# A change to a kernel

A Trainium2 kernel in raw Bass. Each change is traced through the code before it is run; then its result is given, and at the end why.

## The inputs

From the reference program:

~~~python
kernel_name = 'mk_flamingo_gated_d4_seqx_r8_97fbf6'
~~~

The reference program's inputs, by name, type and shape:

~~~text
x: float32 [2, 512, 128]
ctx_1024: float32 [2, 77, 128]
mask_1x1xSxS2_bk1: bool [1, 1, 512, 77]
mask_BxSx1_ik1: int32 [2, 512, 1]
g_xattn: float32 [4]
g_ffn: float32 [4]
L0_xattn_Wq: float32 [128, 128]
L0_xattn_Wk: float32 [128, 128]
L0_xattn_Wv: float32 [128, 128]
L0_xattn_Wp: float32 [128, 128]
L0_xattn_bp: float32 [128]
L0_xattn_lq1: float32 [4]
L0_xattn_lk1: float32 [4]
L0_xattn_lq2: float32 [4]
L0_xattn_lk2: float32 [4]
L0_xattn_subln_w: float32 [8]
L0_ffn_router_w: float32 [128, 8]
L0_ffn_w1: float32 [8, 128, 512]
L0_ffn_w2: float32 [8, 512, 128]
L1_xattn_Wq: float32 [128, 128]
L1_xattn_bq: float32 [128]
L1_xattn_Wk: float32 [128, 128]
L1_xattn_bk: float32 [128]
L1_xattn_Wv: float32 [128, 128]
L1_xattn_bv: float32 [128]
L1_xattn_Wo: float32 [128, 128]
L1_xattn_bo: float32 [128]
L1_ffn_W_r: float32 [128, 128]
L1_ffn_W_k: float32 [128, 128]
L1_ffn_W_v: float32 [128, 128]
L1_ffn_mu_r: float32 [128]
L1_ffn_mu_k: float32 [128]
L2_xattn_Wq: float32 [128, 128]
L2_xattn_bq: float32 [128]
L2_xattn_Wk: float32 [128, 128]
L2_xattn_bk: float32 [128]
L2_xattn_Wv: float32 [128, 128]
L2_xattn_bv: float32 [128]
L2_xattn_Wo: float32 [128, 128]
L2_xattn_bo: float32 [128]
L2_ffn_router_w: float32 [8, 128]
L2_ffn_router_bias: float32 [8]
L2_ffn_sw1: float32 [128, 256]
L2_ffn_sw3: float32 [128, 256]
L2_ffn_sw2: float32 [256, 128]
L2_ffn_ew1: float32 [8, 128, 128]
L2_ffn_ew2: float32 [8, 128, 128]
L3_xattn_Wq: float32 [128, 128]
L3_xattn_bq: float32 [128]
L3_xattn_Wk: float32 [128, 128]
L3_xattn_bk: float32 [128]
L3_xattn_Wv: float32 [128, 128]
L3_xattn_bv: float32 [128]
L3_xattn_Wo: float32 [128, 128]
L3_xattn_bo: float32 [128]
L3_ffn_mosa_router_w: float32 [128, 8]
L3_ffn_mosa_wqkv: float32 [128, 8, 192]
L3_ffn_mosa_wo: float32 [512, 128]
L3_ffn_dense_wqkv: float32 [128, 8, 192]
L3_ffn_dense_wo: float32 [512, 128]
~~~

## The kernel

This version passes the check below. Parts that the changes do not touch are left out, as marked.

~~~python
from contextlib import ExitStack
import numpy as np
import concourse.bass as bass
from concourse import mybir
F32 = mybir.dt.float32
I32 = mybir.dt.int32
U8 = mybir.dt.uint8
ALU = mybir.AluOpType
ACT = mybir.ActivationFunctionType
AX = mybir.AxisListType
D = 128
B = 2
# ... lines 13 to 15 left out
TB = T // 128
SK = 77
# ... lines 18 to 20 left out
EPS = 1e-5
# ... lines 22 to 24 left out
ATTN = [dict(layer=0, nsub=4, nh=8, qd=32, mrow=32, scale=0.5),
        dict(layer=2, nsub=2, nh=8, qd=64, mrow=64, scale=8 ** -0.5),
        dict(layer=3, nsub=2, nh=4, qd=64, mrow=64, scale=128 ** -0.5)]
# ... lines 28 to 33 stand in the diff
SEL = T // 8
FIRST_SPARSE = 4
SPARSE = [(0, "columns"), (0, "ranks")]
# ... lines 37 to 45 left out
def signals(c):
    units = B * c["nsub"]
    parts = units * len(c["chunks"])
    first = B if c["layer"] == 0 else 0
    return dict(q_zeroed=1, keys=1, k_placed=1, values=B, v_placed=B, query=B if c["layer"] == 0 else units, q_placed=units,
                k_built=units, scores=units * TB, max_taken=units * TB, max_rows=units, max_placed=units,
                shifted=parts, probs=parts, weighed=parts, p_masked=parts if c["layer"] == 2 else 0, o_taken=units,
                dens=B, recs=B, rec_bcast=B * c["nsub"] // 2, normed=first, att_raw=first, att_sq=first, rms_ms=first, rms_eps=first, rms_r=first,
                rms_wide=first, rms_bcast=first, att_done=B, projected=B, y_placed=B)
POOL_SET = dict(ones=11, iota=12, keep=14, mask3=15, slots=19, last=24)
def before(a, name):
    return sum(signals(c)[name] for c in ATTN[:a])
def columns(*widths):
    at, out = 0, {}
    for name, w in widths:
        out[name] = (at, at + w)
        at += w
    out["_"] = at
    return out
CONST = columns(("ident", 128), ("center", 128), ("tri", 128), ("ones", 128), ("mean", 1),
                ("head8", 16), ("head8mean", 16), ("block8", 128), ("firstw", 64), ("slot0", 64),
                ("slotid", 8), ("vmask8", 320), ("vmask16", 192), ("vone8", 40), ("vone16", 12),
                ("kmask4", 8), ("kmask8", 8), ("kmask16", 4))
CONST3 = columns(("causal", 128), ("ropec", 512), ("ropes", 512), ("tab", 256), ("iota64", 64))
COLS = columns(("g", 8), ("lq1", 4), ("lk1", 4), ("lq2", 4), ("lk2", 4), ("subln", 1), ("bp", 1),
               ("bo1", 1), ("bo2", 1), ("bo3", 1), ("bq1", 1), ("mur", 1), ("muk", 1),
               ("bq2", 2), ("bk2", 2), ("bq3", 2), ("bk3", 2), ("rbias", 64))
ROWS = columns(("bk1", 128), ("bv1", 128), ("bv2", 128), ("bv3", 128))
def constants():
    c = np.zeros((128, CONST["_"]), np.float32)
# ... lines 76 to 82 left out
    put("ones", np.ones((128, 128)))
    put("mean", np.full((128, 1), 1.0 / D))
# ... lines 85 to 122 left out
def build(nc, A, out):
    with ExitStack() as ctx:
        sems = {}
        def S(name):
            if name not in sems:
                sems[name] = ctx.enter_context(nc.semaphore(name))
            return sems[name]
        def sb(name, shape, dt=F32):
            return ctx.enter_context(nc.sbuf_tensor(name, shape, dt))
        PS = ctx.enter_context(nc.psum_tensor("PS", [128, 8, 512], F32))
# ... lines 133 to 137 left out
        ctxr = sb("ctxr", [128, B, 8 * SK])
        ctxf = ctxr[:].rearrange("p b k -> p (b k)")
        wa = sb("wa", [128, 4, 4, 128])
        wa0, wa1, wa2, wa3 = (wa[:, n] for n in range(4))
# ... lines 142 to 159 left out
        def C(name, p=128):
            lo, hi = CONST[name]
            return cst[0:p, lo:hi]
# ... lines 163 to 168 left out
        def R(name):
            lo, hi = ROWS[name]
            return rows[0:1, lo:hi]
# ... lines 172 to 176 left out
        mhalf = sb("mhalf", [128, 64])
# ... lines 178 to 181 left out
        kT = sb("kT", [64, 4, B * SK])
        keys = sb("keys", [128, 8 * 8 * SK])
        half_ = 4 * 8 * SK
        KA = [keys[:, :].rearrange("p (b s k) -> p b s k", b=B, s=4),
# ... lines 186 to 189 left out
        VA = [va8, va8, sb("va16", [128, B, 2, 3, 68])]
        PTB = sb("PTB", [128, 8, T])
        QA = PTB[:].rearrange("p (b s) t -> p b s t", b=B)
# ... lines 193 to 201 left out
        rms = sb("rms", [128, B, 64])
        rmsr = sb("rmsr", [128, B, TB, 16])
# ... lines 204 to 242 left out
        loads = [[("xT", x[:]), ("const", cst[:])],
# ... lines 244 to 249 left out
                 [("wa3", wa3), ("minus2", keys[64:68, half_:half_ + 16 * SK])],
                 [("const3", cst3[:]), ("wd", wd[:]), ("wod", wod[:]), ("wom", wom[:])],
                 [("wm", wm[:])]]
        lot = {name: n for n, group in enumerate(loads) for name, _ in group}
        @block.sync
        def _(sp):
            for n, group in enumerate(loads):
                if n == lot["wm"]:
                    sp.wait_ge(S("x_ready"), 2 * 6)
                if n == lot["minus1"]:
                    sp.wait_ge(S("x_ready"), 2)
                for name, dst in group:
                    if name == "minus0":
                        sp.wait_ge(S("pool_set"), 1)
                    shape, src = dst.shape, A[name]
                    if len(shape) == 3:
                        src = src.rearrange("p (a b) -> p a b", a=shape[1])
                    elif len(shape) == 4:
                        src = src.rearrange("p (a b c) -> p a b c", a=shape[1], b=shape[2])
                    sp.dma_start(dst, src).then_inc(S(f"loaded_{n}"), 16)
            for b in range(B):
                sp.wait_ge(S("x_ready"), 2 * 8 + b + 1 - 2)
                sp.dma_start(out[:, b * T:(b + 1) * T], x[:, b * T:(b + 1) * T]).then_inc(S("stored"), 16)
            sp.wait_ge(S("stored"), 16 * B)
        def arrived(eng, *names):
            for n in sorted({lot[name] for name in names}):
                eng.wait_ge(S(f"loaded_{n}"), 16 * len(loads[n]))
# ... lines 277 to 285 left out
        def _(pe):
            def mm(o, l, r, start=True, stop=True):
                return nc.tensor.matmul(o, l, r, start=start, stop=stop, skip_group_check=True)
            def layernorm(i):
                for b in range(B):
                    k = 2 * i + b + 1
                    if i == 0:
                        if b == 0:
                            arrived(pe, "xT", "const")
                    else:
                        pe.wait_ge(S("x_ready"), k - 2)
                    mm(PS[:, 2 * b, :], C("center"), xb[b]).then_inc(S("ln_centered"), 1)
                for b in range(B):
                    k = 2 * i + b + 1
                    pe.wait_ge(S("ln_act"), 2 * k - 1)
                    for t in range(TB):
                        last = mm(PS[:, 2 * b + 1, t:t + 1], sq[:, b, t * 128:(t + 1) * 128], C("mean"))
                    last.then_inc(S("ln_var"), 1)
                for b in range(B):
                    k = 2 * i + b + 1
                    pe.wait_ge(S("ln_rstd"), k)
                    for t in range(TB):
# ... lines 308 to 332 stand in the diff
                    pe.wait_ge(S("ln_h"), 2 * i + b + 1)
                    if a == 0:
                        mm(PS[:, 4 + b, :], w[:, 0, :], h[b]).then_inc(s_("query"), 1)
                    else:
                        if b == 1:
                            pe.wait_ge(s_("v_placed"), before(a, "v_placed") + 2)
                        for s in range(nsub):
                            mm(PS[0:qd, 4 + 2 * b + s, :], w[:, 0, s * qd:(s + 1) * qd], h[b]).then_inc(s_("query"), 1)
                units = [(b, s) for b in range(B) for s in range(nsub)]
                arrived(pe, f"minus{a}")
                pe.wait_ge(S("pool_set"), POOL_SET["ones"])
                pe.wait_ge(s_("q_zeroed"), before(a, "q_zeroed") + 1)
                def scores(u):
                    b, s = units[u]
                    if s == 0:
                        pe.wait_ge(s_("k_built"), before(a, "k_built") + nsub * (b + 1))
                        pe.wait_ge(s_("q_placed"), before(a, "q_placed") + nsub * (b + 1))
                    for t in range(TB):
# ... lines 351 to 353 left out
                        for j in range(c["rows"] // 308):
                            last = mm(PS[:, 2 * (n % 2) + j, 0:308], QA[:, b, s, t * 128:(t + 1) * 128],
                                      KA[a][:, b, s, j * 308:(j + 1) * 308])
                        last.then_inc(s_("scores"), 1)
                def maxima(u):
                    b, s = units[u]
                    pe.wait_ge(s_("max_taken"), before(a, "max_taken") + TB * (u + 1))
                    if u == 0:
                        pe.wait_ge(s_("q_placed"), before(a, "q_placed") + nsub * B)
                    for name, n in cleared(u):
                        pe.wait_ge(s_(name), before(a, name) + n)
                    for t in range(TB):
                        last = nc.tensor.transpose(PS[0:nh, 7, t * 128:(t + 1) * 128], mx[:, b, s, t, 0:nh], ident)
                    last.then_inc(s_("max_rows"), 1)
# ... lines 368 to 374 stand in the diff
                    nc_ = len(chunks)
                    pe.wait_ge(s_("max_placed"), before(a, "max_placed") + u + 1)
                    def pv(j):
                        g = u * nc_ + j
                        m = chunks[j][1]
# ... lines 380 to 382 left out
                        last = mm(PS[0:64 + nh, 6, :], VA[a][0:m, b, s % 2, j, :], PT[0:m, g % 4, :],
                                  start=(j == 0), stop=(j == nc_ - 1))
                        last.then_inc(s_("weighed"), 1)
                    for j, (c0, m) in enumerate(chunks):
# ... lines 387 to 389 left out
                        mm(PS[0:m, 4 + g % 2, :], KA[a][:, b, s, c0:c0 + m],
                           QA[:, b, s, :]).then_inc(s_("shifted"), 1)
# ... lines 392 to 396 left out
                            step()
                    pv(nc_ - 1)
# ... lines 399 to 404 stand in the diff
                        for s in range(nsub):
                            at = t * 32 + s * nh
                            last = nc.tensor.transpose(PS[:, 7, at:at + nh], den[0:nh, s, t * 128:(t + 1) * 128],
                                                       ident[0:nh, 0:nh])
                    last.then_inc(s_("dens"), 1)
                def spread(b, z):
                    if z == 0:
                        pe.wait_ge(s_("recs"), before(a, "recs") + b + 1)
# ... lines 413 to 422 left out
                def mean_squares(b):
                    pe.wait_ge(s_("att_sq"), before(a, "att_sq") + b + 1)
                    for t in range(TB):
                        last = mm(PS[:, 7, t * 16:(t + 1) * 16], sq[:, b, t * 128:(t + 1) * 128], C("head8mean"))
# ... lines 427 to 434 left out
                def project(b):
                    pe.wait_ge(s_("att_done"), before(a, "att_done") + b + 1)
                    mm(PS[:, 7, :], w[:, 3, :], att[:, b, :]).then_inc(s_("projected"), 1)
                def ending(b):
                    yield lambda: dens(b)
                    yield lambda: spread(b, 0)
# ... lines 441 to 446 stand in the diff
                def step():
                    if todo:
                        todo.pop(0)()
                scores(0)
                maxima(0)
                for u in range(len(units)):
# ... lines 453 to 456 left out
                    if units[u][1] == nsub - 1:
                        todo += ending(units[u][0])
                while todo:
                    step()
                pe.wait_ge(s_("y_placed"), before(a, "y_placed") + B)
            def moe():
                layernorm(1)
                arrived(pe, "rw0")
                for b in range(B):
                    pe.wait_ge(S("ln_h"), 2 + b + 1)
                    for t in range(TB):
                        n = b * TB + t
# ... lines 469 to 484 stand in the diff
                last.then_inc(S("moe_slots"), 1)
                for t in range(NT):
                    last = nc.tensor.transpose(PS[:, 6 + t // 4, (t % 4) * 128:(t % 4) * 128 + 128],
# ... lines 488 to 493 stand in the diff
                    if e >= 2:
                        pe.wait_ge(S("moe_gelu"), e - 1)
# ... lines 496 to 507 left out
                def combine(e):
# ... lines 509 to 515 left out
                for e in range(E):
                    if e + 1 < E:
                        up(e + 1)
                    if e >= 1:
                        combine(e - 1)
                    down(e)
                combine(E - 1)
            def linear():
                arrived(pe, "rows", "wa1")
                for b in range(B):
                    for j, bias in ((1, "bk1"), (2, "bv1")):
                        o = PS[0:SK, 4, (j - 1) * 256 + b * 128:(j - 1) * 256 + b * 128 + 128]
                        mm(o, ctxr[:, b, 0:SK], wa1[:, j, :], stop=False)
                        last = mm(o, C("ones", 1)[:, 0:SK], R(bias), start=False)
                last.then_inc(S("lin_kv"), 1)
                layernorm(2)
                pe.wait_ge(S("lin_kf"), 1)
                for b in range(B):
                    mm(PS[:, 5, b * 128:(b + 1) * 128], kf[:, b, :], vs[:, b, :])
                    last = mm(PS[:, 5, 256 + b * 16:256 + b * 16 + 16], kf[:, b, :], C("ones", SK)[:, 0:16])
# ... lines 536 to 605 left out
            def final_layer():
# ... lines 607 to 619 left out
                def values(n):
# ... lines 621 to 652 left out
                def weigh(u, k):
# ... lines 654 to 659 left out
                    at = hd // 2 * 192 + hd % 2 * 64
# ... lines 661 to 673 left out
                def sparse(b, s):
                    if s is None:
                        return
                    if (b, s) == (1, "gather"):
                        pe.wait_ge(S("x_ready"), 2 * 7 + 1)
# ... lines 679 to 741 left out
                for n in range(TB):
# ... lines 743 to 746 left out
                    values(n)
# ... lines 748 to 753 left out
                values(4)
                pe.wait_ge(S("sp_htok"), 2)
                values(5)
                scores(0)
                for n in (6, 7):
                    pe.wait_ge(S("d_v_placed"), n - 1)
                    values(n)
                pe.wait_ge(S("pool_set"), POOL_SET["slots"])
                maxima(0)
                for u in range(NU):
# ... lines 764 to 772 left out
                    if u == FIRST_SPARSE:
                        arrived(pe, "wm", "wod", "wom")
# ... lines 775 to 788 left out
                        spread(r - 1)
                    sparse(*slot(u, 2))
                pe.wait_ge(S("d_normed"), NU // 2 - 1)
# ... lines 792 to 804 stand in the diff
            A_ = nc.scalar.activation
            def layernorm(i):
                for b in range(B):
# ... lines 808 to 826 stand in the diff
                    for s in range(nsub):
                        if a == 0:
                            act.wait_ge(s_("query"), before(a, "query") + b + 1)
                            nc.scalar.copy(QA[0:qd, b, s, :],
                                           PS[s * qd:(s + 1) * qd, 4 + b, :]).then_inc(s_("q_placed"), 1)
                        else:
                            act.wait_ge(s_("query"), before(a, "query") + nsub * b + s + 1)
                            A_(QA[0:qd, b, s, :], PS[0:qd, 4 + 2 * b + s, :], ACT.Identity,
                               bias=V(qbias, qd, s)).then_inc(s_("q_placed"), 1)
                units = [(b, s) for b in range(B) for s in range(nsub)]
                chunks = c["chunks"]
                def place(u):
                    b, s = units[u]
                    act.wait_ge(s_("max_rows"), before(a, "max_rows") + u + 1)
                    nc.scalar.copy(QA[mr:mr + nh, b, s, :], PS[0:nh, 7, :]).then_inc(s_("max_placed"), 1)
# ... lines 842 to 847 stand in the diff
                todo = []
                def step():
                    if todo:
                        todo.pop(0)()
                nothing = lambda: None
                place(0)
                for u, (b, s) in enumerate(units):
                    for j, (c0, m) in enumerate(chunks):
                        g = u * len(chunks) + j
# ... lines 857 to 859 left out
                        A_(PT[0:m, g % 4, :], PS[0:m, 4 + g % 2, :], ACT.Exp,
                           scale=c["scale"]).then_inc(s_("probs"), 1)
# ... lines 862 to 864 left out
                            step()
                    if len(chunks) == 3:
# ... lines 867 to 873 stand in the diff
                    step()
            def moe():
                layernorm(1)
                for b in range(B):
                    act.wait_ge(S("moe_logits"), b + 1)
                    nc.scalar.copy(htok[:, b * TB:(b + 1) * TB, :],
# ... lines 880 to 885 stand in the diff
                act.wait_ge(S("moe_slots"), 2)
                for k in range(2):
                    nc.scalar.copy(gateb[:, k * 512:(k + 1) * 512], PS[:, 6 + k, :]).then_inc(S("moe_bcopied"), 1)
                for e in range(E):
# ... lines 890 to 892 left out
                    A_(hid[:, e % 2, :], PS[:, 4 + e % 2, :], ACT.Gelu_apprx_tanh).then_inc(S("moe_gelu"), 1)
            def linear():
                layernorm(2)
# ... lines 896 to 898 left out
                for b in range(B):
                    act.wait_ge(S("lin_proj"), b + 1)
                    act.wait_ge(S("lin_att"), b + 1)
                    A_(yb[:, b, :], PS[:, 6 + b, :], ACT.Identity, bias=V("bo1")).then_inc(S("lin_y"), 1)
            def rwkv():
                layernorm(3)
                for b in range(B):
                    act.wait_ge(S("mix_up"), 2 * b + 1)
                    A_(yb[:, b, :], PS[:, 4 + 2 * b, :], ACT.Sigmoid).then_inc(S("mix_act"), 1)
                    act.wait_ge(S("mix_up"), 2 * b + 2)
                    A_(PTB[:, b, :], PS[:, 5 + 2 * b, :], ACT.Relu).then_inc(S("mix_act"), 1)
            def experts():
                layernorm(5)
                act.wait_ge(S("ex_logits"), 1)
                A_(rt[:, 0, :], PS[:, 6, 0:64], ACT.Sigmoid).then_inc(S("ex_sig"), 1)
                for n in range(20):
# ... lines 915 to 922 left out
                    A_(PTB[:, 4 + n % 4, :], PS[:, 2 + n % 2, :],
                       ACT.Silu if n < 4 else ACT.Gelu).then_inc(S("ex_act"), 1)
            def final_layer():
                layernorm(7)
# ... lines 927 to 939 left out
                def values(n):
# ... lines 941 to 948 left out
                def sparse(b, s):
# ... lines 950 to 958 left out
                    elif s == "swapped":
                        act.wait_ge(S("sp_product"), made(b, s))
                        A_(sps[:, 0, :], PS[64:128, 7, 0:8], ACT.Exp, scale=-1.0).then_inc(S("sp_gate"), 1)
                    elif s == "scores":
                        act.wait_ge(S("sp_diff"), b + 1)
                        A_(spp, sdiff, ACT.Exp, scale=HP ** -0.5).then_inc(S("sp_p"), 1)
# ... lines 965 to 969 left out
                for n in range(TB):
                    values(n)
# ... lines 972 to 974 left out
                for n in range(TB, NT):
                    values(n)
                act.wait_ge(S("pool_set"), POOL_SET["slots"])
                max_row(0)
                for u in range(NU):
                    r, z = divmod(u, 2)
                    for k in range(4):
# ... lines 982 to 985 left out
                        A_(PTB[:, g % 4, k * 128:512], PS[:, 4 + g % 2, k * 128:512], ACT.Exp,
                           scale=HP ** -0.5).then_inc(S("d_probs"), 1)
# ... lines 988 to 1002 left out
                    sparse(*slot(u, 2))
            arrived(act, "cols")
# ... lines 1005 to 1017 stand in the diff
            link = Chain(dve, "dve_own")
            v = nc.vector
            def layernorm(i):
                for b in range(B):
                    dve.wait_ge(S("ln_var"), 2 * i + b + 1)
                    v.tensor_scalar(veps[:, b, :], PS[:, 2 * b + 1, 0:TB], EPS, None, ALU.add).then_inc(S("ln_veps"), 1)
                for b in range(B):
                    k = 2 * i + b + 1
                    dve.wait_ge(S("ln_bcast"), k)
                    dve.wait_ge(S("ln_act"), 2 * k)
                    v.tensor_tensor(h[b], xc[:, b, :], PS[:, 2 * b + 1, :], ALU.mult).then_inc(S("ln_h"), 1)
            def widen(dst, src, width):
                n = src.shape[2]
                return v.tensor_copy(dst.rearrange("p (t n w) -> p t n w", t=TB, n=n),
                                     src.unsqueeze(3).to_broadcast([128, TB, n, width]))
# ... lines 1033 to 1057 stand in the diff
                    b, s = units[u]
                    for t in range(TB):
                        n = TB * u + t
                        dve.wait_ge(s_("scores"), before(a, "scores") + n + 1)
                        nb = c["rows"] // 308
                        src = PS[:, 2 * (n % 2):2 * (n % 2) + nb, 0:308].rearrange("p j (h k) -> p j h k", k=SK)
                        if a == 1:
                            dst = sm[:, n % 2, :].rearrange("p (j h k) -> p j h k", j=2, k=SK)
                            for j in range(2):
                                ins = v.tensor_tensor(dst[:, j], src[:, j],
                                                      mbias[:, t, :].unsqueeze(1).to_broadcast([128, 4, SK]), ALU.add)
                            link(ins)
                            src = dst
                        v.tensor_reduce(mx[:, b, s, t, 0:nh].rearrange("p (j h) -> p j h", h=4), src, AX.X, ALU.max).then_inc(s_("max_taken"), 1)
                def take(u):
                    b, s = units[u]
                    for j, (c0, m) in enumerate(chunks):
                        if a == 1:
                            g = u * len(chunks) + j
# ... lines 1077 to 1081 left out
                    if len(chunks) == 3:
                        step()
                    dve.wait_ge(s_("weighed"), before(a, "weighed") + len(chunks) * (u + 1))
                    z = s % 2
                    v.tensor_copy(OT[64 * z:64 * z + 64, b, s // 2, :], PS[0:64, 6, :])
                    v.tensor_copy(den[0:nh, s, :], PS[64:64 + nh, 6, :]).then_inc(s_("o_taken"), 1)
                def reciprocals(b):
                    dve.wait_ge(s_("dens"), before(a, "dens") + b + 1)
                    link(v.reciprocal(rec[:, b, :, 0:nsub * nh],
                                      PS[:, 7, 0:128].rearrange("p (t n) -> p t n", t=TB)[:, :, 0:nsub * nh]))
                    for z in range(nsub // 2):
                        ins = widen(xc[:, z, :], rec[:, b, :, 2 * z * nh:2 * (z + 1) * nh], 64 // nh)
                    ins.then_inc(s_("recs"), 1)
                def normalise(b):
                    dve.wait_ge(s_("rec_bcast"), before(a, "rec_bcast") + nsub // 2 * b + 1)
# ... lines 1097 to 1101 left out
                def combine(b):
                    dve.wait_ge(s_("rec_bcast"), before(a, "rec_bcast") + 2 * b + 2)
                    link(v.tensor_tensor(OT[:, b, 1, :], OT[:, b, 1, :], PS[:, 7, :], ALU.mult))
                    v.scalar_tensor_tensor(att[:, b, :], OT[:, b, 1, :], small[:, 4:5], OT[:, b, 0, :],
# ... lines 1106 to 1112 stand in the diff
                    dve.wait_ge(s_("rms_bcast"), before(a, "rms_bcast") + b + 1)
                    v.scalar_tensor_tensor(att[:, b, :], att[:, b, :], small[:, 5:6], PS[:, 7, :], ALU.mult,
                                           ALU.mult).then_inc(s_("att_done"), 1)
                def add(b):
                    dve.wait_ge(s_("y_placed"), before(a, "y_placed") + b + 1)
                    if a == 2:
                        link(v.tensor_tensor(yb[:, b, :], yb[:, b, :], mask3f[:, b * T:(b + 1) * T], ALU.mult))
                    residual(b, layer)
                todo = []
                def step():
                    if todo:
                        todo.pop(0)()
                maxima(0)
                for u, (b, s) in enumerate(units):
                    if u + 1 < len(units):
                        maxima(u + 1)
# ... lines 1129 to 1135 stand in the diff
                    step()
            def first_max(vals, out_, tmp, m):
                v3 = lambda t: t.rearrange("p (t e) -> p t e", e=8)
                link(v.tensor_reduce(m, v3(vals), AX.X, ALU.max))
                link(v.tensor_tensor(v3(tmp), v3(vals), m.unsqueeze(2).to_broadcast([128, 8, 8]), ALU.is_equal))
                link(v.tensor_tensor(tmp, tmp, C("firstw"), ALU.mult))
                link(v.tensor_reduce(m, v3(tmp), AX.X, ALU.max))
                link(v.tensor_tensor(v3(out_), v3(tmp), m.unsqueeze(2).to_broadcast([128, 8, 8]), ALU.is_equal))
            v3 = lambda t: t.rearrange("p (t e) -> p t e", e=8)
            def moe():
                layernorm(1)
# ... lines 1147 to 1149 left out
                v.tensor_tensor(v3(rt[:, 1, :]), v3(rt[:, 0, :]), r8t[:, 0, :].unsqueeze(2).to_broadcast([128, 8, 8]),
# ... lines 1151 to 1161 left out
                link(v.reciprocal(r8t[:, 6, :], r8t[:, 7, :]))
# ... lines 1163 to 1165 left out
                link(v.tensor_tensor(rt[:, 7, :], C("slot0"), rt[:, 3, :], ALU.mult))
                link(v.tensor_reduce(r8t[:, 3, :], v3(rt[:, 7, :]), AX.X, ALU.add))
                link(v.tensor_scalar(r8t[:, 4, :], r8t[:, 2, :], float(CAP), 4096.0, ALU.is_gt, ALU.mult))
                link(v.tensor_tensor(r8t[:, 4, :], r8t[:, 4, :], r8t[:, 3, :], ALU.add))
                link(v.scalar_tensor_tensor(r8t[:, 5, :], r8t[:, 2, :], -1.0, r8t[:, 4, :], ALU.add, ALU.add))
                dve.wait_ge(S("pool_set"), POOL_SET["iota"])
# ... lines 1172 to 1182 stand in the diff
                        dve.wait_ge(S("moe_combined"), e - 1)
                    v.tensor_scalar(G[:, e % 2, :], destb[:], C("slotid")[:, e:e + 1], None,
                                    ALU.is_equal).then_inc(S("moe_GT"), 1)
# ... lines 1186 to 1191 left out
            def linear():
                dve.wait_ge(S("lin_kv"), 1)
                link(v.tensor_scalar(kf[:], PS[0:SK, 4, 0:256].rearrange("p (b f) -> p b f", b=B), 8 ** -0.5, 0.0,
                                     ALU.mult, ALU.max))
                link(v.tensor_scalar(kf[:], kf[:], 1e-6, None, ALU.add))
                v.tensor_copy(vs[:], PS[0:SK, 4, 256:512].rearrange("p (b f) -> p b f", b=B)).then_inc(S("lin_kf"), 1)
                layernorm(2)
                dve.wait_ge(S("lin_sum"), 1)
                v.tensor_tensor(kvm[:], PS[:, 5, 0:256].rearrange("p (b f) -> p b f", b=B),
                                C("block8").unsqueeze(1).to_broadcast([128, B, 128]), ALU.mult)
                v.tensor_tensor(ksh[:], PS[:, 5, 256:288].rearrange("p (b f) -> p b f", b=B),
                                C("head8").unsqueeze(1).to_broadcast([128, B, 16]), ALU.mult).then_inc(S("lin_kvm"), 1)
# ... lines 1204 to 1207 left out
                for b in range(B):
                    dve.wait_ge(S("lin_num"), b + 1)
                    link(v.tensor_scalar(rms[:, b, :], PS[:, 4 + b, 0:64], 1e-8, None, ALU.add))
                    link(v.reciprocal(rmsr[:, b, :, :], rms[:, b, :].rearrange("p (t n) -> p t n", t=TB)))
                    widen(xc[:, b, :], rmsr[:, b, :, :], 8).then_inc(S("lin_rec"), 1)
# ... lines 1213 to 1219 left out
            def rwkv():
                layernorm(3)
# ... lines 1222 to 1234 left out
            def experts():
                layernorm(5)
# ... lines 1237 to 1263 left out
                for b in range(B):
                    dve.wait_ge(S("ex_down"), 19 + b)
                    v.scalar_tensor_tensor(xb[b], PS[:, b, :], tg[:, 6:7], xb[b], ALU.mult,
                                           ALU.add).then_inc(S("x_ready"), 1)
            def final_layer():
# ... lines 1269 to 1284 left out
                def diagonal(u, k):
# ... lines 1286 to 1288 left out
                    v.scalar_tensor_tensor(blk, blk, BIG, C("tri"), ALU.min, ALU.mult).then_inc(S("d_masked"), 1)
# ... lines 1290 to 1307 left out
                def one_hots(b):
                    for t in range(TB):
                        at = t * 16 + b * 8
# ... lines 1311 to 1315 left out
                def sparse(b, s):
# ... lines 1317 to 1379 left out
                    elif s == "y":
                        dve.wait_ge(S("last_y"), b + 1)
                        v.scalar_tensor_tensor(xb[b], PS[:, 7, :], tg[:, 7:8], xb[b], ALU.mult,
                                               ALU.add).then_inc(S("x_ready"), 1)
# ... lines 1384 to 1388 left out
                v.tensor_tensor(first, first, C3("ropec", 0, 32).unsqueeze(1).to_broadcast([32, 2, T]),
# ... lines 1390 to 1421 left out
            arrived(dve, "cols", "const")
# ... lines 1423 to 1434 left out
            attention(0, 0, 0)
# ... lines 1436 to 1439 left out
            attention(1, 4, 2)
            experts()
            dve.wait_ge(S("pool_set"), POOL_SET["mask3"])
            attention(2, 6, 3)
            final_layer()
        @block.gpsimd
        def _(pool):
            g = nc.gpsimd
            def layernorm(i):
# ... lines 1449 to 1475 stand in the diff
                    qk, swapped = QK[r % 3][0:32], den4[:]
                    if r == 0:
                        qk, swapped = qk[:, 1:4:2, :], den4[:, 1:4:2, :]
                    pool.wait_ge(S("d_raw"), 4 * (r + 1))
                    g.tensor_tensor(qk, qk, C3("ropec", 0, 32).unsqueeze(1).to_broadcast([32, qk.shape[1], T]),
# ... lines 1481 to 1489 left out
                for ones in (keys[:, 0:6 * 768], mask3f[:, 0:768], ctxf[:, 0:768]):
                    g.memset(ones.rearrange("p (n d) -> p n d", d=192)[:, :, 64:128], 1.0).then_inc(S("pool_set"), 1)
# ... lines 1492 to 1494 left out
            g.memset(keys[:, :], 0.0).then_inc(S("pool_set"), 1)
            g.memset(mhalf[:], -0.5).then_inc(S("pool_set"), 1)
            g.memset(hp[:, :, 0:1], 0.0).then_inc(S("pool_set"), 1)
            pool.wait_ge(S("pool_set"), 3)
            arrived(pool, "const")
            for a, one, nh in ((0, "vone8", 8), (2, "vone16", 4)):
                for b in range(B):
# ... lines 1502 to 1511 stand in the diff
            g.tensor_scalar(mbias[:], maskq[:], NEG, None, ALU.mult).then_inc(S("pool_set"), 1)
# ... lines 1513 to 1525 stand in the diff
    A = {}
    A["xT"] = i["x"].reshape(N, D).T
    c = i["ctx_1024"].transpose(2, 0, 1)
    A["ctx"] = np.tile(c, (1, 1, 8)).reshape(D, -1)
    def pack(*ws):
        return np.concatenate([w for w in ws], 1)
    for l, o in ((0, "Wp"), (1, "Wo"), (2, "Wo"), (3, "Wo")):
        A[f"wa{l}"] = pack(*(i[f"L{l}_xattn_{n}"].T for n in ("Wq", "Wk", "Wv", o)))
# ... lines 1534 to 1554 left out
    cols = np.zeros((128, COLS["_"]), f)
# ... lines 1556 to 1562 left out
    for name, key in (("bp", "L0_xattn_bp"), ("bo1", "L1_xattn_bo"), ("bo2", "L2_xattn_bo"), ("bo3", "L3_xattn_bo"),
# ... lines 1564 to 1571 left out
    m = i["mask_1x1xSxS2_bk1"].reshape(T, SK)
    A["maskr"] = m.T[np.arange(5 * 128) % SK].reshape(5, 128, T).transpose(1, 0, 2).reshape(128, -1)
    A["maskq"] = m.reshape(TB, 128, SK).transpose(1, 0, 2).reshape(128, -1)
# ... lines 1575 to 1577 left out
def kernel(**inputs):
# ... lines 1579 to 1582 left out
    A = {k: nc.dram_tensor(k + "_dram", a.shape, mybir.dt.from_np(a.dtype), kind="ExternalInput").ap()
# ... lines 1584 to 1589 left out
~~~

## The check

Each version is built for the chip and then run in the instruction-level simulator with its race detector on. The run must end, and the outputs must be finite and agree with the reference within bounds. A version can fail by a data race, a semaphore race, a deadlock, NaN or inf, wrong values, a read of memory that it has not written, or a refusal by the build. The simulator fills memory that was never written with NaN and refuses most reads of bytes that still belong to an earlier tile.

## Change 1, to the kernel above

~~~diff
--- before.py
+++ after.py
@@ -28,6 +28,8 @@
 for _c in ATTN:
     _c["rows"] = _c["nh"] * SK
     _c["chunks"] = [(c, min(128, _c["rows"] - c)) for c in range(0, _c["rows"], 128)]
+KBANK = [4, 7, 6]
+VBANK = [(6, 6), (2, 4), (2, 3)]
 NHD = 8
 HP = 64
 ROT = 32
@@ -308,25 +310,31 @@
                         last = nc.tensor.transpose(PS[:, 2 * b + 1, t * 128:(t + 1) * 128],
                                                    rstd[:, b, t:t + 1].to_broadcast([128, 128]), ident)
                     last.then_inc(S("ln_bcast"), 1)
-            def attention(a, i, w, kbias):
+            def context(a, w, vbias):
+                c = ATTN[a]
+                nsub, qd, chunks = c["nsub"], c["qd"], c["chunks"]
+                s_ = lambda n: S("at_" + n)
+                arrived(pe, *(["ctx", "wa0"] if a == 0 else [f"wa{c['layer']}"]))
+                for s in range(nsub):
+                    last = mm(PS[0:qd, KBANK[a] + s // 2, (s % 2) * 154:(s % 2) * 154 + 154], w[:, 1, s * qd:(s + 1) * qd],
+                              ctxr[:, :, 0:SK])
+                last.then_inc(s_("keys"), 1)
+                for b in range(B):
+                    if b == 1 and a == 0:
+                        pe.wait_ge(s_("v_placed"), 1)
+                    for j, (c0, m) in enumerate(chunks):
+                        o = PS[0:m, VBANK[a][b] + j // 4, (j % 4) * 128:(j % 4) * 128 + 128]
+                        last = mm(o, ctxr[:, b, c0:c0 + m], w[:, 2, :], stop=not vbias)
+                        if vbias:
+                            last = mm(o, C("ones", 1)[:, 0:m], R(vbias), start=False)
+                    last.then_inc(s_("values"), 1)
+            def attention(a, i, w):
                 c = ATTN[a]
                 nsub, nh, qd, mr = c["nsub"], c["nh"], c["qd"], c["mrow"]
                 chunks = c["chunks"]
                 s_ = lambda n: S("at_" + n)
-                arrived(pe, *(["ctx", "wa0"] if a == 0 else [f"wa{c['layer']}"]))
-                for s in range(nsub):
-                    last = mm(PS[0:qd, 4 + s // 2, (s % 2) * 154:(s % 2) * 154 + 154], w[:, 1, s * qd:(s + 1) * qd],
-                              ctxr[:, :, 0:SK])
-                last.then_inc(s_("keys"), 1)
-                for b in range(B):
-                    if b == 1:
-                        pe.wait_ge(s_("v_placed"), before(a, "v_placed") + 1)
-                    for j, (c0, m) in enumerate(chunks):
-                        o = PS[0:m, 6 + j // 4, (j % 4) * 128:(j % 4) * 128 + 128]
-                        last = mm(o, ctxr[:, b, c0:c0 + m], w[:, 2, :], stop=not kbias)
-                        if kbias:
-                            last = mm(o, C("ones", 1)[:, 0:m], R(kbias), start=False)
-                    last.then_inc(s_("values"), 1)
+                if a == 0:
+                    context(0, w, None)
                 layernorm(i)
                 pe.wait_ge(s_("k_placed"), before(a, "k_placed") + 1)
                 for b in range(B):
@@ -368,7 +376,7 @@
                 def cleared(u):
                     if u in (0, 1) or u <= nsub:
                         return []
-                    return {(0, 5): [("recs", 1)], (0, 6): [("rms_eps", 1)], (0, 7): [("y_placed", 1)],
+                    return {(0, 5): [("recs", 1)], (0, 6): [("rms_eps", 1)], (0, 7): [("rms_eps", 1)],
                             (1, 3): [("recs", 1)], (2, 3): [("recs", 1)]}[a, u]
                 def weigh(u):
                     b, s = units[u]
@@ -399,6 +407,8 @@
                     if nc_ == 3:
                         step()
                 def dens(b):
+                    if b == 1:
+                        pe.wait_ge(s_("y_placed"), before(a, "y_placed") + 1)
                     pe.wait_ge(s_("o_taken"), before(a, "o_taken") + nsub * (b + 1))
                     pe.wait_ge(s_("max_placed"), before(a, "max_placed") + min(nsub * (b + 1) + 1, len(units)))
                     for t in range(TB):
@@ -441,6 +451,9 @@
                     if a == 0:
                         yield lambda: spread(b, 1)
                         yield lambda: mean_squares(b)
+                        if b == 0:
+                            for _ in range(3):
+                                yield lambda: None
                         yield lambda: rms_spread(b)
                     yield lambda: project(b)
                 todo, unit = [], [0]
@@ -469,16 +482,21 @@
                         nc.tensor.transpose(PS[:, 4 + b, t * 128:(t + 1) * 128], h[b][:, t * 128:(t + 1) * 128], ident)
                         last = mm(PS[:, 6, n * 8:n * 8 + 8], h[b][:, t * 128:(t + 1) * 128], rw0[:, 0:8])
                     last.then_inc(S("moe_logits"), 1)
+                pe.wait_ge(S("moe_htok"), 2)
+                context(1, wa2, "bv2")
+                pe.wait_ge(S("at_k_placed"), 2)
                 pe.wait_ge(S("moe_prefix"), 1)
                 mm(PS[:, 7, 0:64], C("tri"), rt[:, 3, :], stop=False)
                 mm(PS[:, 7, 0:64], C("ones"), rt[:, 4, :], start=False).then_inc(S("moe_cum"), 1)
-                pe.wait_ge(S("moe_htok"), 2)
                 for t in range(NT):
                     pe.wait_ge(S("moe_G"), t + 1)
                     for k in range(2):
                         last = mm(PS[:, k, :], htok[:, t, :], G[:, t % 2, k * 512:(k + 1) * 512],
                                   start=(t == 0), stop=(t == NT - 1))
                     last.then_inc(S("moe_gathered"), 1)
+                pe.wait_ge(S("at_v_placed"), 4)
+                context(2, wa3, "bv3")
+                pe.wait_ge(S("at_k_placed"), 3)
                 for t in range(NT):
                     last = nc.tensor.transpose(PS[:, 4 + t // 4, (t % 4) * 128:(t % 4) * 128 + 128],
                                                r8t[:, 5, t:t + 1].to_broadcast([128, 128]), ident)
@@ -488,6 +506,7 @@
                                                r8t[:, 6, t:t + 1].to_broadcast([128, 128]), ident)
                 last.then_inc(S("moe_slots"), 1)
                 arrived(pe, "w1", "w2")
+                pe.wait_ge(S("at_v_placed"), 6)
                 pe.wait_ge(S("moe_ein"), 2)
                 pe.wait_ge(S("moe_bcopied"), 4)
                 def up(e):
@@ -792,13 +811,13 @@
                 dens(NU // 2 - 1)
                 spread(NU // 2 - 1)
                 sparse(1, "y")
-            attention(0, 0, wa0, None)
+            attention(0, 0, wa0)
             moe()
             linear()
             rwkv()
-            attention(1, 4, wa2, "bv2")
+            attention(1, 4, wa2)
             experts()
-            attention(2, 6, wa3, "bv3")
+            attention(2, 6, wa3)
             final_layer()
         @block.scalar
         def _(act):
@@ -808,19 +827,27 @@
                     act.wait_ge(S("ln_centered"), 2 * i + b + 1)
                     A_(sq[:, b, :], PS[:, 2 * b, :], ACT.Square).then_inc(S("ln_act"), 1)
                     nc.scalar.copy(xc[:, b, :], PS[:, 2 * b, :]).then_inc(S("ln_act"), 1)
-            def attention(a, i, kbias, obias, kfunc, qbias):
+            def context(a, kbias, kfunc):
                 c = ATTN[a]
-                nsub, nh, qd, mr = c["nsub"], c["nh"], c["qd"], c["mrow"]
+                nsub, qd = c["nsub"], c["qd"]
                 s_ = lambda n: S("at_" + n)
                 act.wait_ge(s_("keys"), before(a, "keys") + 1)
+                if a > 0:
+                    act.wait_ge(s_("k_built"), before(a, "k_built"))
                 for s in range(nsub):
-                    src = PS[0:qd, 4 + s // 2, (s % 2) * 154:(s % 2) * 154 + 154]
+                    src = PS[0:qd, KBANK[a] + s // 2, (s % 2) * 154:(s % 2) * 154 + 154]
                     dst = kT[0:qd, s, :]
                     if a > 0:
                         last = A_(dst, src, kfunc, bias=V(kbias, qd, s))
                     else:
                         last = nc.scalar.copy(dst, src)
                 last.then_inc(s_("k_placed"), 1)
+            def attention(a, i, obias, qbias):
+                c = ATTN[a]
+                nsub, nh, qd, mr = c["nsub"], c["nh"], c["qd"], c["mrow"]
+                s_ = lambda n: S("at_" + n)
+                if a == 0:
+                    context(0, None, None)
                 layernorm(i)
                 act.wait_ge(s_("q_zeroed"), before(a, "q_zeroed") + 1)
                 for b in range(B):
@@ -842,6 +869,11 @@
                 def square(b):
                     act.wait_ge(s_("att_raw"), before(a, "att_raw") + b + 1)
                     A_(sq[:, b, :], att[:, b, :], ACT.Square).then_inc(s_("att_sq"), 1)
+                def root(b):
+                    if b == 1:
+                        act.wait_ge(s_("rms_eps"), 2)
+                        A_(rmsr[:, b, :, :], rms[:, b, :].rearrange("p (t n) -> p t n", t=TB),
+                           ACT.Sqrt).then_inc(s_("rms_r"), 1)
                 def project(b):
                     act.wait_ge(s_("projected"), before(a, "projected") + b + 1)
                     A_(yb[:, b, :], PS[:, 7, :], ACT.Identity, bias=V(obias)).then_inc(s_("y_placed"), 1)
@@ -867,7 +899,8 @@
                         step()
                     if s == nsub - 1:
                         if a == 0:
-                            todo += [nothing, nothing, lambda b=b: square(b), nothing, nothing, lambda b=b: project(b)]
+                            todo += [nothing, nothing, lambda b=b: square(b), lambda b=b: root(b)]
+                            todo += [nothing] * (4 if b == 0 else 1) + [lambda b=b: project(b)]
                         else:
                             todo += [nothing, nothing, lambda b=b: project(b)]
                 while todo:
@@ -880,6 +913,8 @@
                                    PS[:, 4 + b, :].rearrange("p (t f) -> p t f", t=TB)).then_inc(S("moe_htok"), 1)
                 act.wait_ge(S("moe_diff"), 1)
                 A_(rt[:, 2, :], rt[:, 1, :], ACT.Exp).then_inc(S("moe_exp"), 1)
+                context(1, "bk2", ACT.Identity)
+                context(2, "bk3", ACT.Tanh)
                 act.wait_ge(S("moe_slots"), 1)
                 for k in range(2):
                     nc.scalar.copy(destb[:, k * 512:(k + 1) * 512], PS[:, 4 + k, :]).then_inc(S("moe_bcopied"), 1)
@@ -1005,13 +1040,13 @@
             A_(tg[:], V("g"), ACT.Tanh).then_inc(S("gates"), 1)
             act.wait_ge(S("lam_dots"), 2)
             A_(small[:, 2:4], small[:, 0:2], ACT.Exp).then_inc(S("gates"), 1)
-            attention(0, 0, None, "bp", None, None)
+            attention(0, 0, "bp", None)
             moe()
             linear()
             rwkv()
-            attention(1, 4, "bk2", "bo2", ACT.Identity, "bq2")
+            attention(1, 4, "bo2", "bq2")
             experts()
-            attention(2, 6, "bk3", "bo3", ACT.Tanh, "bq3")
+            attention(2, 6, "bo3", "bq3")
             final_layer()
         @block.vector
         def _(dve):
@@ -1033,25 +1068,31 @@
             def residual(b, gate):
                 v.scalar_tensor_tensor(xb[b], yb[:, b, :], tg[:, gate:gate + 1], xb[b], ALU.mult,
                                        ALU.add).then_inc(S("x_ready"), 1)
+            def context(a):
+                c = ATTN[a]
+                nh, chunks = c["nh"], c["chunks"]
+                s_ = lambda n: S("at_" + n)
+                vm = C("vmask8" if nh == 8 else "vmask16").rearrange("p (c f) -> p c f", f=64)
+                full = [j for j, (_, m) in enumerate(chunks) if m == 128]
+                for b in range(B):
+                    dve.wait_ge(s_("values"), before(a, "values") + b + 1)
+                    for z in range(2):
+                        n = len(full)
+                        v.tensor_tensor(VA[a][:, b, z, 0:n, 0:64],
+                                        PS[:, VBANK[a][b], 0:n * 128].rearrange("p (c f) -> p c f", f=128)[:, :, z * 64:z * 64 + 64],
+                                        vm[:, 0:n, :], ALU.mult)
+                        m = chunks[-1][1]
+                        at = (n % 4) * 128 + z * 64
+                        last = v.tensor_tensor(VA[a][0:m, b, z, n, 0:64], PS[0:m, VBANK[a][b] + n // 4, at:at + 64], vm[0:m, n, :],
+                                               ALU.mult)
+                    last.then_inc(s_("v_placed"), 1)
             def attention(a, i, layer):
                 c = ATTN[a]
                 nsub, nh, qd = c["nsub"], c["nh"], c["qd"]
                 chunks = c["chunks"]
                 s_ = lambda n: S("at_" + n)
-                vm = C("vmask8" if nh == 8 else "vmask16").rearrange("p (c f) -> p c f", f=64)
-                full = [j for j, (_, m) in enumerate(chunks) if m == 128]
-                for b in range(B):
-                    dve.wait_ge(s_("values"), before(a, "values") + b + 1)
-                    for z in range(2):
-                        n = len(full)
-                        v.tensor_tensor(VA[a][:, b, z, 0:n, 0:64],
-                                        PS[:, 6, 0:n * 128].rearrange("p (c f) -> p c f", f=128)[:, :, z * 64:z * 64 + 64],
-                                        vm[:, 0:n, :], ALU.mult)
-                        m = chunks[-1][1]
-                        at = (n % 4) * 128 + z * 64
-                        last = v.tensor_tensor(VA[a][0:m, b, z, n, 0:64], PS[0:m, 6 + n // 4, at:at + 64], vm[0:m, n, :],
-                                               ALU.mult)
-                    last.then_inc(s_("v_placed"), 1)
+                if a == 0:
+                    context(0)
                 layernorm(i)
                 units = [(b, s) for b in range(B) for s in range(nsub)]
                 def maxima(u):
@@ -1106,7 +1147,12 @@
                                            ALU.mult, ALU.add).then_inc(s_("att_raw"), 1)
                 def root(b):
                     dve.wait_ge(s_("rms_ms"), before(a, "rms_ms") + b + 1)
-                    v.tensor_scalar(rms[:, b, :], PS[:, 7, 0:64], EPS, None, ALU.add).then_inc(s_("rms_eps"), 1)
+                    if b == 0:
+                        v.tensor_scalar(rms[:, b, :], PS[:, 7, 0:64], EPS, None, ALU.add).then_inc(s_("rms_eps"), 1)
+                    else:
+                        link(v.tensor_scalar(rms[:, b, :], PS[:, 7, 0:64], EPS, None, ALU.add))
+                        v.reciprocal(rms[:, b, :], rms[:, b, :]).then_inc(s_("rms_eps"), 1)
+                def repeat(b):
                     dve.wait_ge(s_("rms_r"), before(a, "rms_r") + b + 1)
                     widen(xc[:, 0, :], rmsr[:, b, :, :], 8).then_inc(s_("rms_wide"), 1)
                 def scale(b):
@@ -1129,7 +1175,9 @@
                     take(u)
                     if s == nsub - 1:
                         if a == 0:
-                            todo += [lambda f=f, b=b: f(b) for f in (reciprocals, normalise, combine, root, scale, add)]
+                            idle = [lambda b: None] * 2 if b == 0 else []
+                            todo += [lambda f=f, b=b: f(b) for f in
+                                     [reciprocals, normalise, combine, root] + idle + [repeat, scale, add]]
                         else:
                             todo += [lambda f=f, b=b: f(b) for f in (reciprocals, normalise, add)]
                 while todo:
@@ -1172,11 +1220,14 @@
                 for t in range(NT):
                     if t >= 2:
                         dve.wait_ge(S("moe_gathered"), t - 1)
+                    if t == 2:
+                        context(1)
                     v.tensor_scalar(G[:, t % 2, :], pool_iota[:], r8t[:, 5, t:t + 1], None,
                                     ALU.is_equal).then_inc(S("moe_G"), 1)
                 dve.wait_ge(S("moe_gathered"), NT)
                 for k in range(2):
                     v.tensor_copy(ein[:, k * 512:(k + 1) * 512], PS[:, k, :]).then_inc(S("moe_ein"), 1)
+                context(2)
                 dve.wait_ge(S("moe_bcopied"), 4)
                 for e in range(E):
                     if e >= 2:
@@ -1449,27 +1500,22 @@
                 for b in range(B):
                     pool.wait_ge(S("ln_veps"), 2 * i + b + 1)
                     g.tensor_tensor(rstd[:, b, :], veps[:, b, :], mhalf[:, 0:TB], ALU.pow).then_inc(S("ln_rstd"), 1)
-            def attention(a, i):
+            def zero_queries(a):
                 c = ATTN[a]
-                nsub, nh, qd, mr = c["nsub"], c["nh"], c["qd"], c["mrow"]
-                s_ = lambda n: S("at_" + n)
-                pool.wait_ge(s_("k_placed"), before(a, "k_placed") + 1)
-                if a == 1:
-                    arrived(pool, "minus1")
-                g.memset(QA if a == 0 else QA[mr:128, :, 0:nsub], 0.0).then_inc(s_("q_zeroed"), 1)
-                pool.wait_ge(s_("q_zeroed"), before(a, "q_zeroed") + 1)
+                if a > 0:
+                    pool.wait_ge(S("ln_rstd"), 4 if a == 1 else 12)
+                g.memset(QA if a == 0 else QA[c["mrow"]:128, :, 0:c["nsub"]], 0.0).then_inc(S("at_q_zeroed"), 1)
+                pool.wait_ge(S("at_q_zeroed"), a + 1)
+            def build(a, b):
+                c = ATTN[a]
+                qd = c["qd"]
                 km = C({0: "kmask4", 1: "kmask8", 2: "kmask16"}[a], qd)
-                for b in range(B):
-                    for s in range(nsub):
-                        g.tensor_tensor(KA[a][0:qd, b, s, :].rearrange("p (n k) -> p n k", k=SK),
-                                        kT[0:qd, s, b * SK:(b + 1) * SK].unsqueeze(1).to_broadcast([qd, nh, SK]),
-                                        km.unsqueeze(2).to_broadcast([qd, nh, SK]), ALU.mult).then_inc(s_("k_built"), 1)
-                layernorm(i)
-                if a == 0:
-                    for b in range(B):
-                        pool.wait_ge(s_("rms_eps"), before(a, "rms_eps") + b + 1)
-                        g.tensor_tensor(rmsr[:, b, :, :], rms[:, b, :].rearrange("p (t n) -> p t n", t=TB),
-                                        mhalf[:].rearrange("p (t n) -> p t n", t=TB), ALU.pow).then_inc(s_("rms_r"), 1)
+                if b == 0:
+                    pool.wait_ge(S("at_k_placed"), before(a, "k_placed") + 1)
+                for s in range(c["nsub"]):
+                    g.tensor_tensor(KA[a][0:qd, b, s, :].rearrange("p (n k) -> p n k", k=SK),
+                                    kT[0:qd, s, b * SK:(b + 1) * SK].unsqueeze(1).to_broadcast([qd, c["nh"], SK]),
+                                    km.unsqueeze(2).to_broadcast([qd, c["nh"], SK]), ALU.mult).then_inc(S("at_k_built"), 1)
             def final_layer():
                 layernorm(7)
                 def rope(r):
@@ -1502,10 +1548,21 @@
                     for z in range(2):
                         last = g.tensor_copy(VA[a][:, b, z, :, 64:64 + nh], C(one).rearrange("p (c n) -> p c n", n=nh))
                         last.then_inc(S("pool_set"), 1)
-            attention(0, 0)
+            zero_queries(0)
+            build(0, 0)
+            layernorm(0)
+            build(0, 1)
+            pool.wait_ge(S("at_rms_eps"), 1)
+            g.tensor_tensor(rmsr[:, 0, :, :], rms[:, 0, :].rearrange("p (t n) -> p t n", t=TB),
+                            mhalf[:].rearrange("p (t n) -> p t n", t=TB), ALU.pow).then_inc(S("at_rms_r"), 1)
             g.iota(pool_iota[:], [[1, 1024]], base=0, channel_multiplier=0,
                    allow_small_or_imprecise_dtypes=True).then_inc(S("pool_set"), 1)
             layernorm(1)
+            arrived(pool, "minus1")
+            zero_queries(1)
+            for a in (1, 2):
+                for b in range(B):
+                    build(a, b)
             arrived(pool, "maskr", "maskq", "mask3")
             pool.wait_ge(S("moe_down"), E)
             g.tensor_scalar(keep, maskr[:], -1.0, 1.0, ALU.mult, ALU.add).then_inc(S("pool_set"), 1)
@@ -1513,13 +1570,15 @@
             g.tensor_copy(mask3f[:], mask3).then_inc(S("pool_set"), 1)
             layernorm(2)
             layernorm(3)
-            attention(1, 4)
+            layernorm(4)
             layernorm(5)
             pool.wait_ge(S("ln_rstd"), 2 * 6)
             for q in range(2):
                 g.memset(QK[q][64:128, 0:2, :], 0.0).then_inc(S("pool_set"), 1)
                 g.memset(QK[q][64:128, 2:4, :], -1.0).then_inc(S("pool_set"), 1)
-            attention(2, 6)
+            pool.wait_ge(S("x_ready"), 2 * 6)
+            zero_queries(2)
+            layernorm(6)
             final_layer()
 def layout(i):
     f = np.float32
~~~

### Trace

1. Hunks in order.
 - KBANK and VBANK name the PSUM banks for key and value projections.
 - PE: `context(a, w, vbias)` is split from `attention`.
 - PE: `cleared` (0,7) now names `rms_eps`; `dens(1)` waits `y_placed`; three empty steps are added for b=0.
 - PE `moe`: `context(1)` and `context(2)`, with waits on `at_k_placed` and `at_v_placed`.
 - ACT: `context`, `root`, a longer todo list for b=0, both contexts after `moe_exp`.
 - DVE: `context`; `root` split into `root`/`repeat`; contexts in `moe` at t=2 and after `ein`.
 - Pool: `zero_queries`, `build`, one pow for b=0, a new order.

2. Bank check for `context(1)` on PE. Keys go to bank 7, partitions 0:64, columns 0:308. Bank 7 last held `project(1)` of attention 0, and `pe.wait_ge(s_("y_placed"), before(a, "y_placed") + B)` covers its ACT read. The next writer is `moe_cum` at PS[:,7,0:64], after `at_k_placed` 2. Values have 616 rows, so five chunks: banks 2,3 for b=0 and 4,5 for b=1. Banks 2,3 are layernorm banks, read before `ln_h`, which PE awaited for both b. Banks 4,5 held htok transposes, covered by `moe_htok` 2. The gather writes only banks 0 and 1. The slot transposes into 4,5 follow `at_v_placed` 4.

3. `context(2)`: keys in bank 6, values in banks 2 and 3 (308 rows, chunks 128, 128, 52, last at column 256). Bank 6 held logits, whose DVE read feeds every `moe_G`, and PE has waited on all eight. Banks 2,3 were drained by `at_v_placed` 4. Bank 6 is released by `at_k_placed` 3 and banks 2,3 by `at_v_placed` 6 before the expert loop. PSUM is clean here.

4. Can the new order deadlock? ACT `context(1)` needs `keys` 2 and `k_built` 8, which is `build(0,*)`. PE waits `at_k_placed` 2, then `moe_prefix`, which DVE raises before it waits `moe_exp`, issued by ACT before its contexts. G tiles 0 and 1 are made, `moe_gathered` 1 arrives, and DVE `context(1)` waits `values` 3 and 4, already issued. PE gets `v_placed` 4 and issues keys 3. ACT `context(2)` needs `k_built` 12. Pool gives it after `ln_rstd` 4, `minus1` (SP needs `x_ready` 2) and `k_placed` 2. DVE `context(2)` needs `values` 6, which PE issues without waiting on ACT. No cycle.

5. kT reuse: `act.wait_ge(s_("k_built"), before(a, "k_built"))` gives 8 for a=1 and 12 for a=2, so Pool has finished reading. KA[0] reuse by `build(1)`: PE reads of attention 0 precede the variance matmuls behind `ln_rstd` 4, and matmuls complete in order by the Trainium skill's TensorE page. KA[2] appears to lie from `half_` on, as the `minus2` destination shows. The KA list is partly left out.

6. `zero_queries(1)` now runs in `moe`, yet `rwkv` later executes `A_(PTB[:, b, :], PS[:, 5 + 2 * b, :], ACT.Relu)` on PTB[:,0] and PTB[:,1], which are QA[:,0,0] and QA[:,0,1]. Are the zeros in rows 64:128 lost? They are, for b=0, s=0 and 1. Rows 72:128 meet zero rows of KA[1], so finite data there adds 0. Rows 64:72 meet the minus rows: the score becomes s - r, with one r per head and token. The maximum is then m - r, `place` overwrites rows 64:72 with it, and the exponent becomes s - m + r. The factor exp(scale*r) is common to numerator and denominator and cancels after `reciprocals`. It fails only if r is large enough to overflow at scale 8^-0.5. Normalised activations make that unlikely, but the scale of the weights is not printed.

7. Ordering of that memset against the ACT Relu: ACT `context(2)` waited `k_built` 12, and the Pool memset was awaited before `build(1)`. `zero_queries(2)` waits `x_ready` 12, meaning after `experts`, whose PTB use is over. ACT waits `q_zeroed` 3 before placing queries.

8. Attention 0, b=0 schedule. PE has nine items: dens, spread 0, spread 1, mean_squares, three empty, rms_spread, project. ACT has 2+1+1+4+1 = 9 and DVE 4+2+3 = 9. For b=1 the counts are 6, 6 and 6. The old `cleared` entries fit three steps a unit with the maxima after the first one. Maxima(7) then sits after item 7, before rms_spread, so the last bank 7 reader among the steps is `root`, and `rms_eps` 1 is the right wait.

9. After that, rms_spread(0) overwrites bank 7, where row maxima 7 must already be placed. The waits of `rms_spread` are in left-out lines. The list `unit = [0]` is declared beside `todo`, which suggests a wait that follows the current unit, but it cannot be confirmed. project(0) to dens(1): `y_placed` +1 covers the bank 7 read. ACT's project(0) comes before its last unit's end, so it does not block.

10. `root(1)`: the tensor_scalar is linked, then reciprocal in place increments `rms_eps` to 2, and ACT takes Sqrt into rmsr[:,1]. The result is (ms+eps)^-0.5, within tolerance by the small sqrt error measured in the Trainium skill's ScalarE page. `rms_r` has two incrementers, Pool for b=0 and ACT for b=1. Can ACT satisfy `rms_r` 1? ACT first needs `rms_eps` 2, which DVE issues after `repeat(0)` has passed `rms_r` 1. Ordered.

11. Pool in attention 0: build(0,1) comes after layernorm(0). PE needs `k_built` 8 only for unit 4, and layernorm does not need it. The q memset is followed by its own wait.

12. VA: `context(1)` rewrites va8[..., 0:64] and leaves the ones columns; attention 0's reads are finished. va16 is separate. DVE inputs all start at partition 0.

13. Moved reads: ctxr was awaited in `context(0)`, and wa2 and wa3 by `arrived`. What of `R("bv2")`, read now before `arrived(pe, "rows", "wa1")` in `linear`? PE's printed waits before it are xT, const, ctx, wa0, minus0, rw0 and wa2. Whether `rows` shares one of those groups is not shown; lines 244 to 249 are left out. If it does not, this may be an unordered read against a DMA. It stays open.

14. Weighing. Printed banks, counts and semaphore orders close, and the lost zeros cancel. The riskiest new accesses are the `rows` read in `context(1)`, whose load group is not printed, and rms_spread on bank 7. `context(2)` is closed by `pe.wait_ge(S("at_v_placed"), 4)`. No printed line shows a failure; if one exists, a data race is the likeliest kind. The forecast is a pass, with moderate confidence.

Verdict before the run: it passes the check (chance of passing: 64 in 100).

### Result

The version passed the check.

## Why change 1 passed

A near version failed with a data race:

~~~text
RaceCondition: Single-core race (core 0)
WRITE(PTB) without proper synchronization with prior op WRITE(PTB) which is Pool instruction #52, but this WRITE is only synchronized with Pool instructions through #51.
Prior Instruction I-4580 :  PL Memset wait:S[ln_rstd]>=12 out=[dt.float32@PTB_set+262144:[[4096, 64], [2048, 2], [1, 1024]]] mode=Const constant=0  update:S[at_q_zeroed]++1
Current Instruction I-2723 : ACT Activation wait:S[ex_up]>=1 out=[dt.float32@PTB_set+2048:[[4096, 128], [1, 512]]] in=[dt.float32@PS_set+1024:[[4096, 128], [1, 512]], 0, 1, 0] func=ActivationFunctionType.Silu  update:S[ex_act]++1
~~~

From that version to this one:

~~~diff
--- before.py
+++ after.py
@@ -1573,9 +1573,10 @@
             layernorm(4)
             layernorm(5)
-            zero_queries(2)
             pool.wait_ge(S("ln_rstd"), 2 * 6)
             for q in range(2):
                 g.memset(QK[q][64:128, 0:2, :], 0.0).then_inc(S("pool_set"), 1)
                 g.memset(QK[q][64:128, 2:4, :], -1.0).then_inc(S("pool_set"), 1)
+            pool.wait_ge(S("x_ready"), 2 * 6)
+            zero_queries(2)
             layernorm(6)
             final_layer()
~~~

The near version broke at `zero_queries(2)`. QA is a view of PTB, and the memset covers partitions 64:128 of slices 0, 1, 4 and 5. `experts` stores its activations with `A_(PTB[:, 4 + n % 4, :], ...)`.

In the near version the memset waits only for `ln_rstd` 12, Pool's own part of layernorm 5, which comes before the expert work. The message names the pair: memset I-4580, Pool #52, against the Silu I-2723 writing from element 2048, which is slice 4. The Silu was synchronized only through Pool #51.

Here `pool.wait_ge(S("x_ready"), 2 * 6)` comes first. DVE makes that count after `ex_down` 19 and 20, so the last expert results are complete before the memset. ACT and PE then wait for `q_zeroed` 3. The rule, two writes of the same bytes by different engines need proper synchronization, comes from the message.

`zero_queries(1)` also runs early, and rwkv's Relu overwrites slices 0 and 1. Those values do no harm if the minus rows, whose contents are not printed, hold -1 for each head: an offset r in rows 64:72 that is not large enough to overflow enters the maxima and cancels in the normalisation, and zero key rows remove the rest. The pass agrees with that; the cancellation was not run separately.

On a chip. No chip run of this version is shown, and a pass in the simulator leaves that open.

The trace in hindsight. The forecast was right. Step 7 decided it, with "`zero_queries(2)` waits `x_ready` 12".

Step 8 is false in "the counts are 6, 6 and 6": for b=1 PE and ACT have 6 items, DVE has 7. Step 4 is false in "which PE issues without waiting on ACT": PE first passes `moe_htok` 2 and `at_k_placed` 2, both raised by ACT; no cycle follows.

Steps 9 and 13 rested on left-out lines, step 5 partly. The result settles, in the simulator, the `rows` read, bank 7 at `rms_spread`, and the size of r in step 6 for these inputs.

To carry over. When a memset of a shared buffer is moved earlier, list every user of that buffer under its other names between the old and the new place. Check that the memset's wait lies after the last of them, or that they are ordered after the memset and what they leave there cannot alter the result.
